# A change to a kernel

A Trainium2 kernel in Tile for eight cores. Each change is traced through the code before it is run; then its result is given, and at the end why.

## The inputs

From the reference program:

~~~python
kernel_name = 'mk_adaln_d1_jaxref_r4_0a29e5'
_drawn_inputs = setup_float32
def setup_float32(seed: int=0):
    np.random.seed(seed)
    _w = jnp.asarray
    def _L0_attn_setup():
        import jax, jax.numpy as jnp
        import numpy as np
        B, C, L = (64, 128, 1024)
        key = jax.random.key(0)
        x = jax.random.normal(key, (B, C, L), dtype=jnp.float32)
        return {'x': x}
    _L0_attn_in = _L0_attn_setup()
    def _L0_ffn_setup():
        import jax, jax.numpy as jnp
        import numpy as np
        D_MODEL = 1024
        D_FF = 2752
        key = jax.random.key(0)
        k1, k2, k3, k4 = jax.random.split(key, 4)
        x = jax.random.normal(k1, (2, 512, D_MODEL), dtype=jnp.float32)
        W_gate = jax.random.normal(k2, (D_FF, D_MODEL), dtype=jnp.float32) * D_MODEL ** (-0.5)
        W_up = jax.random.normal(k3, (D_FF, D_MODEL), dtype=jnp.float32) * D_MODEL ** (-0.5)
        W_down = jax.random.normal(k4, (D_MODEL, D_FF), dtype=jnp.float32) * D_FF ** (-0.5)
        return {'x': x, 'W_gate': W_gate, 'W_up': W_up, 'W_down': W_down}
    _L0_ffn_in = _L0_ffn_setup()
    _L0_c = _w((lambda *s: np.random.randn(*s).astype(np.float32) * 0.05)(2, 1024))
    _L0_wmod = _w((lambda *s: np.random.randn(*s).astype(np.float32) * 0.05)(1024, 6 * 1024) * 1024 ** (-0.5))
    _d = {'L0_attn_x': _L0_attn_in['x'], 'L0_ffn_W_gate': _L0_ffn_in['W_gate'], 'L0_ffn_W_up': _L0_ffn_in['W_up'], 'L0_ffn_W_down': _L0_ffn_in['W_down'], 'L0_c': _L0_c, 'L0_wmod': _L0_wmod}
    _x0 = _d['L0_attn_x']
    _d['L0_attn_x'] = jax.random.normal(jax.random.fold_in(jax.random.key(0), 1), (2, 2048, 1024), dtype=_x0.dtype)
    del _x0
    return _d
def setup_float32(seed=0):
    import zlib
    import numpy as np
    out = dict(_drawn_inputs(seed))
    spreads = {}
    factors = {}
    for name, (base, spread) in spreads.items():
        noise = np.random.default_rng([zlib.crc32(name.encode()), seed]).standard_normal(out[name].shape)
        drawn = base * np.exp(spread * noise) if base else spread * noise
        out[name] = jnp.asarray(drawn.astype(out[name].dtype))
    for name, factor in factors.items():
        out[name] = (out[name] * factor).astype(out[name].dtype)
    return out
def setup_inputs():
    return {k: jnp.asarray(v).astype(jnp.bfloat16) for k, v in setup_float32(0).items()}
~~~

## The kernel

This version passes the check below.

~~~python
import numpy as np
import concourse.bass as bass
import concourse.tile as tile
from concourse import mybir
from concourse.masks import make_identity
from concourse.replica_groups import get_cc_xor_peer_info
ALL = ("core_a", "core_b", "hbm")
BF = mybir.dt.bfloat16
F32 = mybir.dt.float32
ACTF = mybir.ActivationFunctionType
ALU = mybir.AluOpType
GROUPS = [list(range(8))]
NB = 8
NJ = 21
LEFT = 64
CHUNKS = [[0, 1], [2, 3, 4], [5, 6, 7, 8, 9], [10, 11, 12, 13, 14], [15, 16, 17, 18, 19, 20, 21]]
WDCH = [list(range(0, 11)), list(range(11, 22))]
def input_shard_spec():
    return {
        "L0_attn_x": (None, ALL, None),
        "L0_ffn_W_gate": (None, ALL),
        "L0_ffn_W_up": (None, ALL),
        "L0_ffn_W_down": (ALL, None),
    }
def kernel(tc, ins, outs):
    nc = tc.nc
    x_d = ins["L0_attn_x"]
    wg_d = ins["L0_ffn_W_gate"]
    wu_d = ins["L0_ffn_W_up"]
    wd_d = ins["L0_ffn_W_down"]
    c_d = ins["L0_c"]
    wm_d = ins["L0_wmod"]
    out = outs[0]
    sel_d = nc.inline_tensor(np.kron(np.eye(2), np.tile(np.eye(5), (8, 1))).astype(np.float32), name="sel_tab")
    hl_d = nc.inline_tensor(np.kron(np.eye(8), np.tile(np.eye(2), (2, 1))).astype(np.float32), name="hl_tab")
    big = tc.tile_pool(name="big", bufs=1)
    per = tc.tile_pool(name="per", bufs=1)
    wrk = tc.tile_pool(name="wrk", bufs=3)
    with big as big, per as per, wrk as wrk, tc.tile_pool(name="drp", bufs=1, space=bass.MemoryType.DRAM) as drp:
        A0 = 0
        B0 = 45056
        C0 = B0 + 47104
        D0 = C0 + 22528
        E0 = D0 + 5120
        F0 = E0 + 8192
        H20 = F0 + 11008
        X10 = H20 + 8192
        XK0 = X10 + 8192
        def tl(pool, shape, dt, name, **k):
            return pool.tile(shape, dt, name=name, **k)
        ch_cols = [sum(256 if j < NJ else 128 for j in ch) for ch in CHUNKS]
        ch_off = [A0, A0 + 8192, A0 + 20480, B0, B0 + 20480]
        st_off = [0, 1024, 2560, 5120, 7680]
        V, SC, GP, PE = nc.vector, nc.scalar, nc.gpsimd, nc.tensor
        SC.preload_act_table_set("natural_log_exp_and_others")
        c_sb = tl(per, [16, 128], BF, "c_sb")
        SC.dma_start(c_sb[:], c_d[:, :].rearrange("b (k p) -> (b k) p", p=128))
        sel = tl(per, [80, 10], F32, "sel")
        hl = tl(per, [32, 16], F32, "hl")
        selb = tl(per, [80, 10], BF, "selb")
        SC.dma_start(sel[:], sel_d[:, :])
        SC.dma_start(hl[:], hl_d[:, :])
        pid = nc.sync.partition_id()
        xs = tl(big, [128, 4, 1024], BF, "xs", offset=B0)
        for i in (0, 2, 1, 3):
            nc.sync.dma_start(xs[:, i, :], x_d[i // 2, (i % 2) * 128:(i % 2 + 1) * 128, :])
        wm = [tl(big, [128, 8, 384], BF, f"wm{h}", offset=B0 + 8192 + 6144 * h) for h in range(2)]
        def load_wm(h):
            for u in range(2):
                nc.sync.dma_start(
                    wm[h][:, 4 * u:4 * u + 4, :],
                    wm_d[512 * u:512 * (u + 1), bass.ds(pid * 384 + 3072 * h, 384)].rearrange("(k p) c -> p k c", p=128))
        NE = 5
        wgu_e = [tl(big, [128, NE * 128], BF, f"w_e{u}", offset=D0 + 2560 * u) for u in range(2)]
        LN = NJ - 2 * NE
        LR = NJ - NE
        w_c1 = [tl(big, [128, NE * 4, 32], BF, f"w_c1{u}", offset=B0 + 20480 + 1280 * u) for u in range(2)]
        w_lt = [tl(big, [128, LN * 4, 32], BF, f"w_lt{u}", offset=B0 + 23040 + 2816 * u) for u in range(2)]
        w_lf = [tl(big, [128, 2, 32], BF, f"w_lf{u}", offset=B0 + 28672 + 128 * u) for u in range(2)]
        wd_e = tl(big, [128, 4, NE * 32], BF, "wd_e", offset=C0 + 12288)
        wd_r = tl(big, [128, 4, LR * 32], BF, "wd_r", offset=C0 + 12288 + 1280)
        wd_lf = tl(big, [64, 4, 32], BF, "wd_lf", offset=C0 + 12288 + 5376)
        def load_early(j0, j1):
            for w_sb, w_d in zip(wgu_e, (wg_d, wu_d)):
                v = w_d[0:NE * 128, :].rearrange("(p j) d -> p j d", j=NE)
                nc.sync.dma_start(w_sb[:, j0 * 128:j1 * 128].rearrange("p (j d) -> p j d", d=128), v[:, j0:j1, :])
        def load_squares(w_sb, w_d, j0, j1):
            v = w_d[NE * 128:NJ * 128, :].rearrange("(h r) d -> h r d", h=32)
            for i in range(4):
                nc.sync.dma_start(w_sb[32 * i:32 * i + 32], v[:, 4 * (j0 - NE):4 * (j1 - NE), 32 * i:32 * i + 32])
        def load_late():
            for w_sb, w_d in zip(w_c1, (wg_d, wu_d)):
                load_squares(w_sb, w_d, NE, 2 * NE)
            for w_sb, w_f, w_d in zip(w_lt, w_lf, (wg_d, wu_d)):
                load_squares(w_sb, w_d, 2 * NE, NJ)
                v = w_d[NJ * 128:2752, :].rearrange("(n h) d -> h n d", h=32)
                for i in range(4):
                    nc.sync.dma_start(w_f[32 * i:32 * i + 32], v[:, :, 32 * i:32 * i + 32])
            for i in range(4):
                for w_sb, o, n in ((wd_e, 0, NE * 32), (wd_r, NE * 128, LR * 32)):
                    nc.sync.dma_start(w_sb[32 * i:32 * i + 32], wd_d[:, o + n * i:o + n * (i + 1)].rearrange("(q a) f -> a q f", a=32))
            for i in range(2):
                nc.sync.dma_start(wd_lf[32 * i:32 * i + 32],
                                  wd_d[:, 2688 + 32 * i:2720 + 32 * i].rearrange("(q a) f -> a q f", a=32))
        load_wm(0)
        load_early(0, NE)
        load_wm(1)
        ident = tl(per, [128, 128], BF, "ident")
        make_identity(nc, ident[:])
        oh = tl(per, [128, 64], BF, "oh")
        V.memset(oh[:], 0.0)
        V.memset(oh[:, 31:32], 1.0)
        ones = tl(per, [128, 128], BF, "ones")
        V.memset(ones[:], 1.0 / 1024.0)
        cst = tl(per, [128, 4, 128], BF, "cst")
        V.memset(cst[:], 0.0)
        for g in range(4):
            V.memset(cst[32 * g:32 * g + 32, g, :], 1.0 / 32.0)
        idf = tl(per, [128, 128], F32, "idf")
        make_identity(nc, idf[:])
        cse = tl(per, [128, 4, 128], BF, "cse")
        GP.memset(cse[:], 0.0)
        msk = tl(per, [128, 2], F32, "msk")
        for g in range(4):
            q = slice(32 * g, 32 * g + 32)
            GP.tensor_copy(cse[q, g, :].rearrange("p (r c) -> p r c", c=32),
                           ident[q, 32 * g:32 * g + 32].rearrange("p (r c) -> p r c", r=1).to_broadcast([32, 4, 32]))
            GP.tensor_scalar(msk[q, 0:1], ident[q, 32 * g + g // 2:32 * g + g // 2 + 1], -1.0, None, op0=ALU.mult)
            GP.tensor_copy(msk[q, 1:2], ident[q, 32 * g + 2 + g // 2:32 * g + 3 + g // 2])
        epst = tl(per, [128, 1], F32, "epst")
        V.memset(epst[:], 1e-5)
        stage = [tl(big, [128, ch_cols[i]], BF, f"stage{i}", offset=F0 + st_off[i]) for i in range(5)]
        stage_d = [tl(per, [128, 11, 128], BF, f"stage_d{i}") for i in range(2)]
        V.memset(stage_d[1][:, 10, :], 0.0)
        x1T = tl(big, [128, NB, 512], BF, "x1T", offset=X10)
        h2 = tl(big, [128, NB, 512], BF, "h2", offset=H20)
        strow = tl(big, [128, 2, 256], BF, "strow", offset=B0 + 36864)
        K1 = tl(per, [128, 3, 8], F32, "K1")
        K2 = tl(per, [128, 3, 8], F32, "K2")
        K3 = tl(per, [128, 3, 8], F32, "K3")
        K4 = tl(per, [128, 3, 8], F32, "K4")
        GP.memset(K2[:, 2, :], 0.0)
        GP.memset(K3[:, 0, :], 0.0)
        def first_chunk(i, alloc, evac):
            pt = alloc([128, 1024], BF, "ptw")
            for n, (j, u) in enumerate((j, u) for j in CHUNKS[i] for u in range(2)):
                PE.transpose(pt[:, 128 * n:128 * n + 128], wgu_e[u][:, j * 128:(j + 1) * 128], ident[:])
            evac(stage[i][:], pt[:, 0:ch_cols[i]])
        def turn_w(i):
            js = [j for j in CHUNKS[i] if j < NJ]
            src = w_c1 if i == 2 else w_lt
            o = js[0] - (NE if i == 2 else 2 * NE)
            dst = stage[i][:, 0:len(js) * 256].rearrange("p (j u h n) -> p j u n h", u=2, n=4, h=32)
            for u in range(2):
                for q in range(len(js)):
                    V.transpose(dst[:, q, u], src[u][:, 4 * (o + q):4 * (o + q) + 4, :])
            if len(js) < len(CHUNKS[i]):
                for u in range(2):
                    V.transpose(stage[i][:, len(js) * 256 + 64 * u:len(js) * 256 + 64 * u + 64],
                                w_lf[u][:].rearrange("p n d -> p (n d)"))
        def turn_wd(js):
            for j in js:
                if j < NE:
                    V.transpose(stage_d[j // 11][:, j % 11, :], wd_e[:].rearrange("p q (h j) -> p j q h", j=NE)[:, j])
                elif j < NJ:
                    V.transpose(stage_d[j // 11][:, j % 11, :],
                                wd_r[:].rearrange("p q (h j n) -> p j q h n", h=8, n=4)[:, j - NE])
                else:
                    V.transpose(stage_d[j // 11][0:LEFT, j % 11, :], wd_lf[:].rearrange("p q h -> p (q h)"))
        wgu = [None] * 5
        def send_chunk(i):
            wgu[i] = tl(big, [128, 8, ch_cols[i]], BF, f"wgu{i}", offset=ch_off[i])
            with tc.collective(replica_groups=GROUPS, shared_outs=[wgu[i][:]], sems=1, stream=f"w{i % 2}") as cc:
                inc = cc.remote_dma_broadcast_einops(wgu[i][:], stage[i][:], remote_sem=cc.sems[0], repeat="R p f -> S p R f")
                cc.wait_inc(cc.sems[0], inc, acquire=[wgu[i][:]])
        psA = tc.tile_pool(name="psA", bufs=1, space=bass.MemoryType.PSUM)
        ET = mybir.EngineType
        sched = tc.manual_schedule(engines={ET.PE, ET.DVE, ET.Activation})
        sched.__enter__()
        with psA as ps:
            def trt(shape, dt, name):
                return tl(ps, shape, dt, name, tag="tr", bufs=2)
            def rowt(name):
                return tl(ps, [128, 512], F32, name, tag="row", bufs=2)
            def xbt(name):
                return tl(ps, [128, 512], F32, name, tag="xb", bufs=4)
            z = tl(big, [128, 4, 1024], BF, "z", offset=B0 + 20480)
            mv = tl(per, [128, 4, 2], F32, "mv")
            rs = tl(per, [128, 4], F32, "rs")
            junk = tl(big, [128, 1024], BF, "junk", offset=C0 + 20480)
            nm = tl(per, [128, 2], F32, "nm")
            qaa = tl(big, [128, 2, 1024], BF, "qaa", offset=C0)
            qab = tl(big, [128, 2, 1024], BF, "qab", offset=C0 + 4096)
            qbb = tl(big, [128, 2, 1024], BF, "qbb", offset=C0 + 8192)
            st = [tl(per, [128, 2, 6], F32, f"st{i}") for i in range(4)]
            def bn(i, h):
                V.bn_stats(st[i][:, h, :], xs[:, i, 512 * h:512 * (h + 1)])
            def aggr(i):
                V.bn_aggr(mv[:, i, :], st[i][:].rearrange("p a b -> p (a b)"))
            def rstd(i, sc=1.0):
                SC.activation(rs[:, i:i + 1], mv[:, i, 1:2], ACTF.Ln, bias=epst[:], scale=sc)
                SC.activation(rs[:, i:i + 1], rs[:, i:i + 1], ACTF.Exp, scale=-0.5)
            def zap(i):
                V.tensor_scalar(z[:, i, :], xs[:, i, :], mv[:, i, 0:1], rs[:, i:i + 1], op0=ALU.subtract, op1=ALU.mult)
            sp = xbt("sp")
            seen = [0]
            def tsum(q, t, src):
                for g in range(4):
                    PE.matmul(sp[32 * g:32 * g + 32, 0:256], oh[:, 31 - q:63 - q], src[:, t, 256 * g:256 * (g + 1)],
                              start=(seen[0] == 0), stop=(seen[0] == 9), tile_position=(0, 32 * g), skip_group_check=True)
                seen[0] += 1
            cT = tl(per, [128, 16], F32, "cT")
            th = tl(per, [128, 16], F32, "th")
            scT = tl(per, [128, 2, 16], BF, "scT")
            ps_c = trt([128, 16], BF, "ps_c")
            PE.transpose(ps_c[:], c_sb[:], ident[0:16, 0:16])
            bn(0, 0)
            bn(0, 1)
            aggr(0)
            SC.activation(junk[:], xs[:, 2, :], ACTF.Copy, accum_out=nm[:, 0:1])
            rstd(0)
            SC.activation(th[:], ps_c[:], ACTF.Exp, scale=-1.0)
            bn(1, 0)
            V.tensor_scalar(nm[:, 1:2], nm[:, 0:1], -1.0 / 1024.0, None, op0=ALU.mult)
            V.tensor_scalar(mv[:, 2, 0:1], nm[:, 0:1], 1.0 / 1024.0, None, op0=ALU.mult)
            SC.activation(junk[:], xs[:, 2, :], ACTF.Square, bias=nm[:, 1:2], accum_out=mv[:, 2, 1:2])
            bn(1, 1)
            aggr(1)
            V.tensor_copy(cT[:], ps_c[:])
            GP.tensor_scalar(th[:], th[:], 1.0, None, op0=ALU.add)
            zap(0)
            V.reciprocal(th[:], th[:])
            GP.tensor_tensor(th[:], th[:], cT[:], op=ALU.mult)
            GP.tensor_copy(scT[:, 0, :], th[:])
            GP.tensor_tensor(scT[:, 1, :], th[:], scT[:, 0, :], op=ALU.subtract)
            rstd(2, 1.0 / 1024.0)
            rstd(1)
            bn(3, 0)
            zap(2)
            GP.tensor_tensor(qbb[:, 0, :], z[:, 2, :], z[:, 2, :], op=ALU.mult)
            bn(3, 1)
            aggr(3)
            zap(1)
            SC.activation(qaa[:, 0, :], z[:, 0, :], ACTF.Square)
            rstd(3)
            SC.activation(qaa[:, 1, :], z[:, 1, :], ACTF.Square)
            V.tensor_tensor(qab[:, 0, :], z[:, 0, :], z[:, 2, :], op=ALU.mult)
            zap(3)
            V.tensor_tensor(qab[:, 1, :], z[:, 1, :], z[:, 3, :], op=ALU.mult)
            SA, CA, GA = range(3)
            scv = scT[:].rearrange("p u (b k) -> p (u b) k", k=8)
            def mod_rows(h):
                pm = rowt(f"pm{h}")
                for k in range(8):
                    PE.matmul(pm[0:4, 0:384], scv[:, :, k], wm[h][:, k, :], start=(k == 0), stop=(k == 7))
                row = tl(per, [4, 384], F32, f"modrow{h}")
                SC.copy(row[:], pm[0:4, 0:384])
                G = tl(per, [32, 384], F32, f"modG{h}")
                with tc.collective(replica_groups=GROUPS, shared_outs=[G[:]], sems=1, stream=f"mod{h}") as cc:
                    inc = cc.remote_dma_broadcast_einops(G[:], row[:], remote_sem=cc.sems[0], repeat="R b f -> S (R b) f")
                    cc.wait_inc(cc.sems[0], inc, acquire=[G[:]])
                return G
            def mod_mm(h, G, alloc):
                pc = alloc(f"pc{h}")[:, 0:48].rearrange("p (j c) -> p j c", j=3)
                for j in range(3):
                    PE.matmul(pc[:, j, :], G[:, j * 128:(j + 1) * 128], hl[:], start=True, stop=True)
                return pc
            def mod_take(h, pc):
                m = tl(per, [128, 2, 3, 8], F32, f"mod{h}")
                for b in range(2):
                    V.tensor_copy(
                        m[:, b].rearrange("p c k -> p (c k)").rearrange("p (r j) -> p r j", j=3),
                        pc.rearrange("p j (r b) -> p b r j", b=2)[:, b])
                return m
            za, zb = z[:, 0:2, :], z[:, 2:4, :]
            warm = trt([128, 512], F32, "warm")
            for _ in range(44):
                PE.matmul(warm[:, 0:128], ident[:], ident[:], start=True, stop=True)
            QAA, QAB, QBB, QZA, QZB = range(5)
            tsum(QZA, 0, za)
            tsum(QZB, 0, zb)
            G0 = mod_rows(0)
            V.tensor_tensor(qbb[:, 1, :], z[:, 3, :], z[:, 3, :], op=ALU.mult)
            tsum(QAA, 0, qaa)
            tsum(QAB, 0, qab)
            tsum(QZA, 1, za)
            tsum(QAA, 1, qaa)
            tsum(QZB, 1, zb)
            tsum(QBB, 0, qbb)
            tsum(QAB, 1, qab)
            tsum(QBB, 1, qbb)
            SC.copy(strow[:, 0, :], sp[:, 0:256])
            V.tensor_tensor(strow[:, 1, :], sp[:, 0:256], strow[:, 0, :], op=ALU.subtract)
            stG = [tl(big, [80, 512], BF, f"stG{x}", offset=E0 + 1024 * x) for x in range(2)]
            with tc.collective(replica_groups=GROUPS, shared_outs=[q[:] for q in stG], sems=1, stream="stat") as cc:
                inc = 0
                for g in range(4):
                    inc += cc.remote_dma_broadcast_einops(
                        stG[g // 2][40 * (g % 2):40 * (g % 2) + 40, :], strow[32 * g:32 * g + 5].rearrange("p u f -> p (u f)"),
                        remote_sem=cc.sems[0], repeat="R q f -> S (R q) f")
                cc.wait_inc(cc.sems[0], inc, acquire=[q[:] for q in stG])
            for i in range(2):
                first_chunk(i, lambda sh, dt, nm: tl(ps, sh, dt, nm, tag="xb", bufs=4), SC.copy)
            V.tensor_copy(selb[:], sel[:])
            send_chunk(0)
            def clamp(eng, dst, src, shape):
                m = tl(wrk, shape, F32, "cl_m", tag="cl_m")
                s = tl(wrk, shape, F32, "cl_s", tag="cl_s")
                eng.scalar_tensor_tensor(m[:], src, -1.0, src, op0=ALU.mult, op1=ALU.max)
                eng.tensor_scalar(m[:], m[:], 0.25, None, op0=ALU.max)
                eng.tensor_scalar(s[:], src, 0.0, 2.0, op0=ALU.is_ge, op1=ALU.mult)
                eng.scalar_tensor_tensor(dst, s[:], -1.0, m[:], op0=ALU.add, op1=ALU.mult)
            NP = 4
            dg = tl(big, [128, 2, NB, 128], BF, "dg", offset=B0 + 8192)
            xb = [None] * NB
            def base_x(k):
                xb[k] = trt([128, 512], F32, f"xb{k}") if k in (7, 3) else (rowt if k in (4, 5) else xbt)(f"xb{k}")
                for i in range(4):
                    PE.matmul(xb[k][:, i * 128:(i + 1) * 128], xs[:, i, k * 128:(k + 1) * 128], ident[:], start=(i == 0), stop=False,
                              skip_group_check=True)
            def base_g(k):
                for b in range(2):
                    PE.matmul(xb[k][:, 256 * b:256 * (b + 1)], dg[:, b, k, :], hT[:, k, 256 * b:256 * (b + 1)], start=False,
                              stop=(k >= 6), skip_group_check=True)
            ptz = {}
            def z_tr(blk):
                pt = trt([128, 2, 512], BF, "ptz")
                for u in range(2):
                    for i in range(4):
                        PE.transpose(pt[:, u, i * 128:(i + 1) * 128], z[:, i, (blk + u) * 128:(blk + u + 1) * 128], ident[:])
                ptz[blk] = pt
            mod = mod_take(0, mod_mm(0, G0, rowt))
            z_tr(6)
            z_tr(0)
            A1 = tl(per, [128, 2, 8], F32, "A1")
            V.tensor_scalar(A1[:], mod[:, :, CA, :], 1.0, None, op0=ALU.add)
            g1 = tl(per, [128, 2, 8], F32, "g1")
            gg = tl(per, [128, 2, 8], F32, "gg")
            clamp(V, g1[:], mod[:, :, GA, :], [128, 2, 8])
            V.tensor_scalar(gg[:], g1[:], 2.0, None, op0=ALU.mult)
            Aa, Ab, sa_, sb_ = A1[:, 0, :], A1[:, 1, :], mod[:, 0, SA, :], mod[:, 1, SA, :]
            GP.tensor_tensor(K1[:, 0, :], Aa, Aa, op=ALU.mult)
            GP.tensor_tensor(K1[:, 1, :], Aa, Ab, op=ALU.mult)
            GP.tensor_tensor(K1[:, 2, :], Ab, Ab, op=ALU.mult)
            GP.tensor_tensor(K2[:, 1, :], Aa, sb_, op=ALU.mult)
            GP.tensor_tensor(K3[:, 1, :], Ab, sa_, op=ALU.mult)
            hT = tl(big, [128, NB, 512], BF, "hT", offset=B0 + 28672)
            Dt = tl(big, [128, NB, 256], BF, "Dt", offset=C0 + 12288)
            def h_blocks(blk, eng, mid=None, pre=False):
                if blk not in ptz:
                    z_tr(blk)
                pt = ptz[blk]
                if pre:
                    mid()
                    mid = None
                for u in range(2):
                    k = blk + u
                    for b in range(2):
                        hs = slice(256 * b, 256 * b + 256)
                        if eng is SC:
                            SC.activation(hT[:, k, hs], pt[:, u, hs], ACTF.Identity,
                                          bias=mod[:, b, SA, k:k + 1], scale=A1[:, b, k:k + 1])
                        else:
                            V.tensor_scalar(hT[:, k, hs], pt[:, u, hs], A1[:, b, k:k + 1], mod[:, b, SA, k:k + 1],
                                            op0=ALU.mult, op1=ALU.add)
                    if u == 0 and mid is not None:
                        mid()
            def dmake(k):
                V.tensor_tensor(Dt[:, k, :], hT[:, k, 256:512], hT[:, k, 0:256], op=ALU.subtract)
            def dgmake(eng, k):
                for b in range(2):
                    eng.tensor_scalar(dg[:, b, k, :], ident[:], gg[:, b, k:k + 1], None, op0=ALU.mult)
            V.scalar_tensor_tensor(K2[:, 0, :], Aa, 2.0, sa_, op0=ALU.mult, op1=ALU.mult)
            V.scalar_tensor_tensor(K3[:, 2, :], Ab, 2.0, sb_, op0=ALU.mult, op1=ALU.mult)
            V.scalar_tensor_tensor(K4[:, 0, :], sa_, 2048.0, sa_, op0=ALU.mult, op1=ALU.mult)
            V.scalar_tensor_tensor(K4[:, 1, :], sa_, 2048.0, sb_, op0=ALU.mult, op1=ALU.mult)
            V.scalar_tensor_tensor(K4[:, 2, :], sb_, 2048.0, sb_, op0=ALU.mult, op1=ALU.mult)
            h_blocks(6, SC)
            h_blocks(0, V)
            G1 = mod_rows(1)
            send_chunk(1)
            for k in range(4):
                dgmake(GP, k)
            for k in (6, 7):
                GP.tensor_tensor(Dt[:, k, :], hT[:, k, 256:512], hT[:, k, 0:256], op=ALU.subtract)
            def dg1(b, k):
                V.tensor_scalar(dg[:, b, k, :], ident[:], gg[:, b, k:k + 1], None, op0=ALU.mult)
            ps_q = rowt("ps_q")[:, 0:40].rearrange("p (q k) -> p q k", k=8)
            E = tl(per, [128, 2, 2, 8], F32, "E")
            h_blocks(2, SC)
            for x in range(2):
                for w in range(2):
                    for u in range(2):
                        PE.matmul(ps_q[:, :, 4 * x + w:4 * x + w + 3:2].rearrange("p q i -> p i q"),
                                  stG[x][:, 256 * u + 128 * w:256 * u + 128 * w + 128], selb[:], start=(u == 0), stop=(u == 1))
            T = tl(per, [128, 3, 3, 8], F32, "T")
            S3 = tl(per, [128, 3, 8], F32, "S3")
            M = tl(per, [128, 2, 8], F32, "M")
            A2 = tl(per, [128, 2, 8], F32, "A2")
            AS = tl(per, [128, 8, 32], BF, "AS")
            GP.memset(AS[:], 0.0)
            SB, CB, GB = range(3)
            kap = tl(per, [128, 2, 8], F32, "kap")
            V.tensor_tensor(T[:, 0], ps_q[:, 0:3, :], K1[:], op=ALU.mult)
            for t, (q, K) in enumerate(((QZA, K2), (QZB, K3))):
                V.tensor_tensor(T[:, 1 + t], K[:], ps_q[:, q:q + 1, :].to_broadcast([128, 3, 8]), op=ALU.mult)
            V.tensor_tensor(T[:, 0], T[:, 0], K4[:], op=ALU.add)
            V.tensor_tensor(T[:, 1], T[:, 1], T[:, 2], op=ALU.add)
            dg1(0, 6)
            V.tensor_tensor(S3[:], T[:, 0], T[:, 1], op=ALU.add)
            dg1(1, 6)
            V.tensor_tensor(M[:], S3[:, 0:2, :], S3[:, 1:3, :], op=ALU.max)
            dg1(0, 7)
            V.tensor_tensor(E[:, 0], S3[:, 0:2, :], M[:], op=ALU.subtract)
            V.tensor_tensor(E[:, 1], S3[:, 1:3, :], M[:], op=ALU.subtract)
            h_blocks(4, SC, lambda: SC.activation(E[:], E[:], ACTF.Exp, scale=float(2048.0 ** -0.5)), True)
            for k in (4, 5):
                GP.tensor_tensor(Dt[:, k, :], hT[:, k, 256:512], hT[:, k, 0:256], op=ALU.subtract)
            for k in (0, 1):
                base_x(k)
                base_g(k)
            dg1(1, 7)
            for k in (6, 2):
                base_x(k)
                base_g(k)
            pc1 = mod_mm(1, G1, rowt)
            base_x(7)
            base_g(7)
            dmake(0)
            dmake(1)
            V.tensor_tensor(M[:], E[:, 0], E[:, 1], op=ALU.add)
            dg1(0, 4)
            V.reciprocal(M[:], M[:])
            dg1(1, 4)
            base_x(4)
            base_g(4)
            V.tensor_tensor(M[:], M[:], g1[:], op=ALU.mult)
            dmake(2)
            V.tensor_tensor(kap[:, 0, :], E[:, 1, 0, :], M[:, 0, :], op=ALU.mult)
            V.scalar_tensor_tensor(kap[:, 1, :], E[:, 0, 1, :], -1.0, M[:, 1, :], op0=ALU.mult, op1=ALU.mult)
            dk = tl(big, [128, 2, 6, 128], BF, "dk", offset=C0)
            def dkmake(k):
                for b in range(2):
                    V.tensor_scalar(dk[:, b, k, :], ident[:], kap[:, b, k:k + 1], None, op0=ALU.mult)
            def kapply(k):
                for b in range(2):
                    PE.matmul(xb[k][:, 256 * b:256 * (b + 1)], dk[:, b, k, :], Dt[:, k, :], start=False, stop=True,
                              skip_group_check=True)
                SC.copy(x1T[:, k, :], xb[k][:])
            def stt(k):
                for b in range(2):
                    V.scalar_tensor_tensor(x1T[:, k, 256 * b:256 * (b + 1)], Dt[:, k, :], kap[:, b, k:k + 1],
                                           xb[k][:, 256 * b:256 * (b + 1)], op0=ALU.mult, op1=ALU.add)
            sqs = {k: tl(big, [128, 512], BF, f"sq{k}", offset=C0 + 4096 + 1024 * k) for k in range(8)}
            def square(eng, k):
                if eng is SC:
                    SC.activation(sqs[k][:], x1T[:, k, :], ACTF.Square)
                else:
                    eng.tensor_tensor(sqs[k][:], x1T[:, k, :], x1T[:, k, :], op=ALU.mult)
            sumn = [0]
            def sums(w, k):
                src = (x1T[:, k, :], sqs[k][:])[w]
                for g in range(4):
                    PE.matmul(ps_s[0][32 * g:32 * g + 32, 128 * w:128 * w + 128], ones[:, 0:32], src[:, 128 * g:128 * g + 128],
                              start=(sumn[0] == 0), stop=(sumn[0] == 2 * NB - 1), tile_position=(0, 32 * g), skip_group_check=True)
                sumn[0] += 1
            a2x = tl(big, [128, NB, 512], BF, "a2x", offset=B0 + 37888)
            def scale(k):
                for b in range(2):
                    hs = slice(256 * b, 256 * b + 256)
                    V.tensor_scalar(a2x[:, k, hs], x1T[:, k, hs], A2[:, b, k:k + 1], None, op0=ALU.mult)
            korder = [0, 1, 6, 2, 3, 4, 5, 7]
            def raw(k):
                for g in range(4):
                    PE.matmul(pr[g][:], wgu[0][:, k, 128 * g:128 * (g + 1)], a2x[:, k, :], start=(k == korder[0]), stop=False,
                              skip_group_check=True)
            dkmake(0)
            kapply(0)
            square(GP, 0)
            dkmake(1)
            kapply(1)
            square(GP, 1)
            dmake(3)
            for k in (5, 3):
                if k == 5:
                    dg1(0, 5)
                    dg1(1, 5)
                base_x(k)
                base_g(k)
            mod2 = mod_take(1, pc1)
            dkmake(2)
            kapply(2)
            V.tensor_scalar(A2[:], mod2[:, :, CB, :], 1.0, None, op0=ALU.add)
            dkmake(3)
            kapply(3)
            scale(0)
            pr = [xbt(f"pr{g}") for g in range(4)]
            stt(6)
            dkmake(4)
            dkmake(5)
            square(SC, 6)
            raw(0)
            kapply(4)
            kapply(5)
            scale(1)
            raw(1)
            V.tensor_copy(AS[:, :, 0:2].rearrange("p k b -> p b k"), A2[:])
            V.tensor_copy(AS[:, :, 2:4].rearrange("p k b -> p b k"), mod2[:, :, SB, :])
            square(SC, 2)
            stt(7)
            scale(6)
            square(SC, 4)
            ps_s = [rowt("ps_s")]
            for k in (0, 1, 2, 3):
                sums(0, k)
            for k in (0, 6):
                sums(1, k)
            square(V, 3)
            square(SC, 7)
            square(V, 5)
            raw(6)
            scale(2)
            scale(3)
            for w, k in ((0, 6), (1, 1), (0, 4), (1, 3), (0, 5), (0, 7), (1, 2), (1, 4), (1, 5), (1, 7)):
                sums(w, k)
            raw(2)
            scale(4)
            scale(5)
            scale(7)
            load_late()
            mean = tl(big, [128, 512], BF, "mean", offset=C0 + 18432)
            rst = tl(big, [128, 512], BF, "rst", offset=C0 + 19456)
            Rm = tl(big, [128, 512], BF, "Rm", offset=C0 + 20480)
            msq = tl(per, [128, 128], F32, "msq")
            sgm = tl(per, [128, 128], F32, "sgm")
            r0 = tl(per, [128, 128], F32, "r0")
            sml = tl(per, [128, 3, 128], BF, "sml")
            def spread(alloc, nm_, table, i):
                pb = alloc(nm_)
                for g in range(4):
                    PE.matmul(pb[:, 128 * g:128 * g + 128], table[:, g, :], sml[:, i, :],
                              start=(g == 0), stop=(g == 3), skip_group_check=True)
                return pb
            def trf(n):
                return trt([128, 512], F32, n)
            def xm(k):
                V.tensor_tensor(h2[:, k, :], x1T[:, k, :], mean[:], op=ALU.subtract)
            SC.activation(msq[:], ps_s[0][:, 0:128], ACTF.Square)
            V.tensor_copy(sml[:, 0, :], ps_s[0][:, 0:128])
            V.tensor_tensor(msq[:], ps_s[0][:, 128:256], msq[:], op=ALU.subtract)
            V.tensor_scalar(r0[:], ps_s[0][:, 0:128], msk[:, 0:1], None, op0=ALU.mult)
            SC.activation(msq[:], msq[:], ACTF.Ln, bias=epst[:])
            SC.activation(sml[:, 1, :], msq[:], ACTF.Exp, scale=-0.5)
            SC.activation(sgm[:], msq[:], ACTF.Exp, scale=0.5)
            pb0 = spread(rowt, "ps_b0", cst, 0)
            SC.copy(mean[:], pb0[:])
            raw(3)
            V.scalar_tensor_tensor(sml[:, 2, :], sgm[:], msk[:, 1:2], r0[:], op0=ALU.mult, op1=ALU.add)
            pas = trt([128, 128], F32, "pas")
            for k in range(NB):
                for g in range(4):
                    PE.matmul(pas[32 * g:32 * g + 32, :], AS[:, k, :], wgu[0][:, k, 128 * g:128 * (g + 1)],
                              start=(k == 0), stop=(k == NB - 1), tile_position=(0, 32 * g), skip_group_check=True)
            pb1 = spread(trf, "ps_b1", cst, 1)
            SC.copy(rst[:], pb1[:])
            asb = tl(per, [128, 128], BF, "asb")
            SC.copy(asb[:], pas[:])
            raw(4)
            xm(0)
            pbr = spread(trf, "ps_br", cse, 2)
            SC.copy(Rm[:], pbr[:])
            raw(5)
            xm(1)
            raw(7)
            for g in range(4):
                PE.matmul(pr[g][:], asb[32 * g:32 * g + 32, :], Rm[32 * g:32 * g + 32, :], start=False, stop=True,
                          tile_position=(32 * g, 0), skip_group_check=True)
            g2 = tl(per, [128, 2, 8], F32, "g2")
            g2r = tl(per, [16, 128], F32, "g2r")
            gbd = drp.tile([2, 1024], F32, name="gbd")
            def aff(k):
                V.tensor_scalar(h2[:, k, 0:256], h2[:, k, 0:256], A2[:, 0, k:k + 1], mod2[:, 0, SB, k:k + 1], op0=ALU.mult, op1=ALU.add)
            for k in range(2, 6):
                xm(k)
            for k in range(NB):
                V.tensor_tensor(h2[:, k, :], h2[:, k, :], rst[:], op=ALU.mult)
                SC.activation(h2[:, k, 256:512], h2[:, k, 256:512], ACTF.Identity, bias=mod2[:, 1, SB, k:k + 1], scale=A2[:, 1, k:k + 1])
                if k:
                    aff(k - 1)
                if k < 2:
                    xm(k + 6)
            aff(NB - 1)
            turn_w(2)
            send_chunk(2)
            actvs = [tl(big, [128, 12, 512], BF, "actv0", offset=C0), tl(big, [128, 10, 512], BF, "actv1", offset=C0 + 12288)]
            def actv(j):
                return actvs[0][:, j, :] if j < 12 else actvs[1][:, j - 12, :]
            for j in range(2):
                tg = tl(wrk, [128, 512], F32, "tg", tag="tg", bufs=2)
                V.tensor_tensor(tg[:], pr[2 * j][:], rst[:], op=ALU.mult)
                sg = tl(wrk, [128, 512], BF, "sg", tag="t512", bufs=5)
                SC.activation(sg[:], tg[:], ACTF.Silu)
                tu = tl(wrk, [128, 512], F32, "tg", tag="tg", bufs=2)
                V.tensor_tensor(tu[:], pr[2 * j + 1][:], rst[:], op=ALU.mult)
                V.tensor_tensor(actv(j), tu[:], sg[:], op=ALU.mult)
        psB = tc.tile_pool(name="psB", bufs=1, space=bass.MemoryType.PSUM, reuse_waits="tile")
        with psB as ps:
            nmm = [0]
            tags = [("mc", 2), ("mc", 2), ("mb", 2), ("mb", 2)] + [("ma", 4)] * 4
            for tg_, bf_ in (("ma", 4), ("mb", 2), ("mc", 2)):
                tl(ps, [128, 512], F32, f"{tg_}_first", tag=tg_, bufs=bf_)
            def mmt(name, shape=(128, 512), dt=F32):
                tag, bufs = tags[nmm[0] % 8]
                nmm[0] += 1
                return tl(ps, list(shape), dt, name, tag=tag, bufs=bufs)
            x1k = tl(big, [128, 4, 1024], BF, "x1k", offset=XK0)
            def residual(t):
                pt = mmt(f"ptx{t}", (128, 1024), BF)
                for blk in range(NB):
                    PE.transpose(pt[:, blk * 128:(blk + 1) * 128], x1T[:, blk, t * 128:(t + 1) * 128], ident[:])
                (SC.copy, V.tensor_copy)[t % 2](x1k[:, t, :], pt[:])
            def wcol(j):
                for i, ch in enumerate(CHUNKS):
                    if j in ch:
                        return wgu[i], (j - ch[0]) * 256
            gb = tl(big, [128, 2, 1024], F32, "gb", offset=E0)
            def gate_rows():
                pgt = mmt("pgt", (16, 128))
                PE.matmul(pgt[:], g2[:].rearrange("p b k -> p (b k)"), idf[:], start=True, stop=True)
                V.tensor_copy(g2r[:], pgt[:])
                nc.sync.dma_start(gbd[:].rearrange("b (k p) -> (b k) p", p=128), g2r[:])
                for b in range(2):
                    nc.sync.dma_start(gb[:, b, :], gbd[b:b + 1, :].to_broadcast([128, 1024]))
            extra = {4: [lambda: residual(0), lambda: residual(1)], 5: [lambda: residual(2), lambda: residual(3)],
                     3: [lambda: turn_w(3), lambda: send_chunk(3)],
                     6: [lambda: turn_w(4), lambda: send_chunk(4)],
                     8: [lambda: turn_wd(range(0, 6))], 9: [lambda: turn_wd(range(6, 11))],
                     10: [lambda: turn_wd(range(11, 17))], 11: [lambda: turn_wd(range(17, 22))],
                     12: [lambda: clamp(V, g2[:], mod2[:, :, GB, :], [128, 2, 8])], 13: [gate_rows]}
            groups = [[j] for j in range(2, NJ)]
            for grp in groups:
                pg = {}
                for j in grp:
                    pg[j] = (mmt("pg"), mmt("pu"))
                for r in range(NB):
                    for j in grp:
                        wt, o = wcol(j)
                        PE.matmul(pg[j][0][:], wt[:, r, o:o + 128], h2[:, r, :], start=(r == 0), stop=(r == 7))
                        PE.matmul(pg[j][1][:], wt[:, r, o + 128:o + 256], h2[:, r, :], start=(r == 0), stop=(r == 7))
                for j in grp:
                    sg = tl(wrk, [128, 512], BF, "sg", tag="t512", bufs=5)
                    SC.activation(sg[:], pg[j][0][:], ACTF.Silu)
                    V.tensor_tensor(actv(j), pg[j][1][:], sg[:], op=ALU.mult)
                for f in extra.get(grp[-1], ()):
                    f()
            V.memset(actv(21)[64:128], 0.0)
            wt, o = wcol(21)
            pl = mmt("pl")
            for r in range(NB):
                PE.matmul(pl[:], wt[:, r, o:o + 128], h2[:, r, :], start=(r == 0), stop=(r == 7))
            sg = tl(wrk, [128, 512], BF, "sg", tag="t512", bufs=5)
            up = tl(wrk, [64, 512], BF, "up", tag="up", bufs=1)
            SC.activation(sg[0:64, :], pl[0:64, :], ACTF.Silu)
            SC.copy(up[:], pl[64:128, :])
            V.tensor_tensor(actv(21)[0:64], up[:], sg[0:64, :], op=ALU.mult)
            wd = [tl(big, [128, 8, 11, 128], BF, f"wd{i}", offset=A0 + 22528 * i) for i in range(2)]
            with tc.collective(replica_groups=GROUPS, shared_outs=[wd[0][:], wd[1][:]], sems=2, stream="wd") as cc:
                incs = []
                for i in range(2):
                    incs.append(cc.remote_dma_broadcast_einops(
                        wd[i][:].rearrange("p r a b -> p r (a b)"), stage_d[i][:].rearrange("p a b -> p (a b)"),
                        remote_sem=cc.sems[i], repeat="R p f -> S p R f"))
                for i in range(2):
                    cc.wait_inc(cc.sems[i], incs[i], acquire=[wd[i][:]])
            pieces = [(t, h * 512, 512) for t in range(4) for h in range(2)]
            pieces = pieces[:-1] + [(3, 512, 256), (3, 768, 256)]
            obs = []
            off = 0
            for t, d0_, w in pieces:
                b = t // 2
                ds = slice(d0_, d0_ + w)
                po = mmt("po")
                for j in range(22):
                    PE.matmul(po[:, 0:w], actv(j)[:, t * 128:(t + 1) * 128],
                              wd[j // 11][:, d0_ // 128:(d0_ + w) // 128, j % 11, :], start=(j == 0), stop=(j == 21))
                ob = tl(big, [128, w], BF, f"ob{len(obs)}", offset=F0 + off)
                off += 2 * w
                tmp = tl(wrk, [128, 512], BF, "tmp", tag="t512", bufs=5)
                V.tensor_tensor(tmp[:, 0:w], po[:, 0:w], gb[:, b, ds], op=ALU.mult)
                V.tensor_tensor(ob[:], tmp[:, 0:w], x1k[:, t, ds], op=ALU.add)
                obs.append(ob)
            sched.__exit__(None, None, None)
            rec_off = [B0 + 7168 * i for i in range(6)] + [H20, X10, X10 + 3584]
            recs = [tl(big, [128, 7, w], BF, f"rec{i}", offset=rec_off[i]) for i, (_, _, w) in enumerate(pieces)]
            with tc.collective(replica_groups=GROUPS, shared_outs=[q[:] for q in recs], sems=len(recs), stream="out") as cc:
                for arm in tc.SwitchCoreId(engines=[ET.Pool, ET.SP], n=128):
                    rank = arm.logical % 8
                    chip = arm.logical - rank
                    if rank:
                        peer = get_cc_xor_peer_info(arm.logical, rank)
                        for i, ob in enumerate(obs):
                            cc.remote_dma(recs[i][:, rank - 1, :], ob[:], remote_sem=cc.sems[i], pid=peer.peer_pid,
                                          routing_id=peer.peer_routing_id, dma_engine_mask=peer.peer_dma_mask)
                    else:
                        cc.wait_entry_barrier(synchronizes=[])
                        inc = sum(get_cc_xor_peer_info(chip + q, q).peer_dma_mask.bit_count() for q in range(1, 8))
                        for i, (t, d0_, w) in enumerate(pieces):
                            ov = out[t // 2].rearrange("(r t p) d -> t p r d", r=8, t=2)[t % 2][:, :, d0_:d0_ + w]
                            cc.wait_inc(cc.sems[i], inc, acquire=[recs[i][:]])
                            nc.sync.dma_start(ov[:, 0, :], obs[i][:])
                            nc.sync.dma_start(ov[:, 1:8, :], recs[i][:])
~~~

## The check

Each version is built for the chip and then run in the instruction-level simulator with its race detector on. The run must end, and the outputs must be finite and agree with the reference within bounds. A version can fail by a data race, a semaphore race, a deadlock, NaN or inf, wrong values, a read of memory that it has not written, or a refusal by the build. The simulator fills memory that was never written with NaN and refuses most reads of bytes that still belong to an earlier tile. Tile gives a tile its slot at its first write; tiles of one tag take their slots in the order in which the code first writes them, while other ready work may be reordered; a deadlock over slots is found when the kernel is built.

## Change 1, to the kernel above

~~~diff
--- before.py
+++ after.py
@@ -145,7 +145,7 @@
             pt = alloc([128, 1024], BF, "ptw")
             for n, (j, u) in enumerate((j, u) for j in CHUNKS[i] for u in range(2)):
                 PE.transpose(pt[:, 128 * n:128 * n + 128], wgu_e[u][:, j * 128:(j + 1) * 128], ident[:])
-            evac(stage[i][:], pt[:, 0:ch_cols[i]])
+            return lambda: evac(stage[i][:], pt[:, 0:ch_cols[i]])
         def turn_w(i):
             js = [j for j in CHUNKS[i] if j < NJ]
             src = w_c1 if i == 2 else w_lt
@@ -249,10 +249,13 @@
             V.tensor_tensor(qab[:, 1, :], z[:, 1, :], z[:, 3, :], op=ALU.mult)
             SA, CA, GA = range(3)
             scv = scT[:].rearrange("p u (b k) -> p (u b) k", k=8)
-            def mod_rows(h):
-                pm = rowt(f"pm{h}")
-                for k in range(8):
+            def mod_part(h, pm, k0, k1):
+                pm = rowt(f"pm{h}") if pm is None else pm
+                for k in range(k0, k1):
                     PE.matmul(pm[0:4, 0:384], scv[:, :, k], wm[h][:, k, :], start=(k == 0), stop=(k == 7))
+                return pm
+            def mod_rows(h, pm=None, k0=0):
+                pm = mod_part(h, pm, k0, 8)
                 row = tl(per, [4, 384], F32, f"modrow{h}")
                 SC.copy(row[:], pm[0:4, 0:384])
                 G = tl(per, [32, 384], F32, f"modG{h}")
@@ -299,8 +302,8 @@
                         stG[g // 2][40 * (g % 2):40 * (g % 2) + 40, :], strow[32 * g:32 * g + 5].rearrange("p u f -> p (u f)"),
                         remote_sem=cc.sems[0], repeat="R q f -> S (R q) f")
                 cc.wait_inc(cc.sems[0], inc, acquire=[q[:] for q in stG])
-            for i in range(2):
-                first_chunk(i, lambda sh, dt, nm: tl(ps, sh, dt, nm, tag="xb", bufs=4), SC.copy)
+            ev0, ev1 = [first_chunk(i, lambda sh, dt, nm: tl(ps, sh, dt, nm, tag="xb", bufs=4), SC.copy) for i in range(2)]
+            ev0()
             V.tensor_copy(selb[:], sel[:])
             send_chunk(0)
             def clamp(eng, dst, src, shape):
@@ -346,25 +349,20 @@
             GP.tensor_tensor(K3[:, 1, :], Ab, sa_, op=ALU.mult)
             hT = tl(big, [128, NB, 512], BF, "hT", offset=B0 + 28672)
             Dt = tl(big, [128, NB, 256], BF, "Dt", offset=C0 + 12288)
-            def h_blocks(blk, eng, mid=None, pre=False):
+            def h_half(blk, u, eng=SC):
                 if blk not in ptz:
                     z_tr(blk)
-                pt = ptz[blk]
-                if pre:
-                    mid()
-                    mid = None
+                pt, k = ptz[blk], blk + u
+                for b in range(2):
+                    hs = slice(256 * b, 256 * b + 256)
+                    if eng is SC:
+                        SC.activation(hT[:, k, hs], pt[:, u, hs], ACTF.Identity, bias=mod[:, b, SA, k:k + 1], scale=A1[:, b, k:k + 1])
+                    else:
+                        V.tensor_scalar(hT[:, k, hs], pt[:, u, hs], A1[:, b, k:k + 1], mod[:, b, SA, k:k + 1],
+                                        op0=ALU.mult, op1=ALU.add)
+            def h_blocks(blk, eng):
                 for u in range(2):
-                    k = blk + u
-                    for b in range(2):
-                        hs = slice(256 * b, 256 * b + 256)
-                        if eng is SC:
-                            SC.activation(hT[:, k, hs], pt[:, u, hs], ACTF.Identity,
-                                          bias=mod[:, b, SA, k:k + 1], scale=A1[:, b, k:k + 1])
-                        else:
-                            V.tensor_scalar(hT[:, k, hs], pt[:, u, hs], A1[:, b, k:k + 1], mod[:, b, SA, k:k + 1],
-                                            op0=ALU.mult, op1=ALU.add)
-                    if u == 0 and mid is not None:
-                        mid()
+                    h_half(blk, u, eng)
             def dmake(k):
                 V.tensor_tensor(Dt[:, k, :], hT[:, k, 256:512], hT[:, k, 0:256], op=ALU.subtract)
             def dgmake(eng, k):
@@ -377,8 +375,7 @@
             V.scalar_tensor_tensor(K4[:, 2, :], sb_, 2048.0, sb_, op0=ALU.mult, op1=ALU.mult)
             h_blocks(6, SC)
             h_blocks(0, V)
-            G1 = mod_rows(1)
-            send_chunk(1)
+            pm1 = mod_part(1, None, 0, 5)
             for k in range(4):
                 dgmake(GP, k)
             for k in (6, 7):
@@ -387,12 +384,13 @@
                 V.tensor_scalar(dg[:, b, k, :], ident[:], gg[:, b, k:k + 1], None, op0=ALU.mult)
             ps_q = rowt("ps_q")[:, 0:40].rearrange("p (q k) -> p q k", k=8)
             E = tl(per, [128, 2, 2, 8], F32, "E")
-            h_blocks(2, SC)
             for x in range(2):
                 for w in range(2):
                     for u in range(2):
                         PE.matmul(ps_q[:, :, 4 * x + w:4 * x + w + 3:2].rearrange("p q i -> p i q"),
                                   stG[x][:, 256 * u + 128 * w:256 * u + 128 * w + 128], selb[:], start=(u == 0), stop=(u == 1))
+            G1 = mod_rows(1, pm1, 5)
+            h_half(2, 0)
             T = tl(per, [128, 3, 3, 8], F32, "T")
             S3 = tl(per, [128, 3, 8], F32, "S3")
             M = tl(per, [128, 2, 8], F32, "M")
@@ -413,7 +411,9 @@
             dg1(0, 7)
             V.tensor_tensor(E[:, 0], S3[:, 0:2, :], M[:], op=ALU.subtract)
             V.tensor_tensor(E[:, 1], S3[:, 1:3, :], M[:], op=ALU.subtract)
-            h_blocks(4, SC, lambda: SC.activation(E[:], E[:], ACTF.Exp, scale=float(2048.0 ** -0.5)), True)
+            SC.activation(E[:], E[:], ACTF.Exp, scale=float(2048.0 ** -0.5))
+            h_half(2, 1)
+            h_blocks(4, SC)
             for k in (4, 5):
                 GP.tensor_tensor(Dt[:, k, :], hT[:, k, 256:512], hT[:, k, 0:256], op=ALU.subtract)
             for k in (0, 1):
@@ -487,6 +487,8 @@
                     dg1(1, 5)
                 base_x(k)
                 base_g(k)
+            ev1()
+            send_chunk(1)
             mod2 = mod_take(1, pc1)
             dkmake(2)
             kapply(2)
~~~

### Trace

1. Hunks in order.
 - `first_chunk` now returns a lambda for its evacuation instead of performing it. This touches a PSUM `ptw` tile (tag "xb", 4 bufs) and `stage[i]`.
 - `mod_rows` is split into `mod_part(h, pm, k0, k1)` and a tail. This touches tag "row" (2 bufs), `scv` and `wm[h]`.
 - Both chunks are transposed as before. `ev0()` runs at once and `ev1` is kept.
 - `h_blocks` is split into `h_half`, and `mid`/`pre` disappear. This touches tag "tr" (2 bufs) and `hT`.
 - `G1 = mod_rows(1)` and `send_chunk(1)` are replaced by `pm1 = mod_part(1, None, 0, 5)`.
 - `h_blocks(2, SC)` leaves its place before the `ps_q` matmuls. After them come `G1 = mod_rows(1, pm1, 5)` and `h_half(2, 0)`.
 - The Exp on `E` becomes a plain line, followed by `h_half(2, 1)` and `h_blocks(4, SC)`.
 - `ev1()` and `send_chunk(1)` come after the `for k in (5, 3)` loop, before `mod_take(1, pc1)`.

2. Names and closures. `ev0, ev1 = [first_chunk(i, ...) for i in range(2)]` gives two lambdas. Each holds its own `i`, `pt` and `evac`, because those are locals of one call of `first_chunk`. `ev0` copies 512 columns and `ev1` 768, out of a 1024-column BF tile, which is 2048 bytes or one bank. ScalarE may read PSUM in any dtype and writes SBUF here, so the operands are legal.

3. `mod_part` accumulation. The first call runs k = 0..4 with start at k = 0. The second, inside `mod_rows(1, pm1, 5)`, runs k = 5, 6, 7 with stop at 7. Between them run the eight `ps_q` matmuls, four of them with start=True. Could those clear the bits of `pm1`? The Trainium skill's PSUM page says a first matmul clears the bits only of the bank and quadrants it writes. `pm1` and `ps_q` are separate live "row" tiles of a full bank each (512 F32), so the partial sum survives.

4. "row" first writes: `pm0`, `pc0`, `pm1`, `ps_q`, `pc1`, `xb4`, `xb5`, `ps_s`, then `ps_b0`. The order is as before.
 - `pm1` needs `pm0`, released by the `modrow0` copy.
 - `ps_q` needs `pc0`, released by `mod_take(0, ...)`, earlier on VectorE.
 - `pc1` needs `pm1`, released by `SC.copy(row[:], pm[0:4, 0:384])`, which now comes after the `ps_q` matmuls. That copy needs only k = 7, already ahead of `pc1` on TensorE.
 - `xb5` needs `pc1`, released by `mod_take` on VectorE, written later than `base_x(5)`. VectorE work before it is `dkmake(0)`, `dkmake(1)`, `dmake(3)` and `dg1`, and none of it reads `xb5`.

 The row tag makes progress.

5. "tr" first writes: `ps_c`, `warm`, `ptz[6]`, `ptz[0]`, `ptz[2]`, `ptz[4]`, `xb7`, `xb3`, `pas`, `ps_b1`, `ps_br`. `ptz[2]` takes the slot of `ptz[6]`, whose ScalarE readers are in `h_blocks(6, SC)`. `ptz[4]` takes the slot of `ptz[0]`, read by VectorE in `h_blocks(0, V)`. `xb7` takes that of `ptz[2]`, whose last reader is `h_half(2, 1)`, behind the Exp. The Exp needs `E` from VectorE, which needs `ps_q`. All of those precede `base_x(7)` on TensorE, so no cycle arises here.

6. `hT` reads. `base_g(2)` reads blocks 2 and 3 only after both halves are written in code order, and `dmake(2)` comes after too. Dropping `mid` loses no dependence: Exp still follows both writes of `E` and precedes `M = E[:,0] + E[:,1]`.

7. "xb", four slots. `base_x` uses `trt` for k in (7, 3), `rowt` for (4, 5), and `xbt` for 0, 1, 6, 2. First writes in order:
 - `sp` → slot 0
 - `ptw` of chunk 0 → slot 1
 - `ptw` of chunk 1 → slot 2
 - `xb0` → slot 3
 - `xb1` → slot 0, released when both `strow` lines have read `sp`
 - `xb6` → slot 1, released by `ev0`
 - `xb2` → needs a seventh allocation.

 Which slot can `xb2` take? The holders at that point are chunk 1's `ptw`, `xb0`, `xb1` and `xb6`.

8. Who releases each of them? `xb0` is released by `SC.copy(x1T[:, k, :], xb[k][:])` in `kapply(0)`; `xb1` by the same copy in `kapply(1)`; `xb6` by `stt(6)`, later still. Chunk 1's `ptw` is released by `ev1()`, which stands after `kapply(0)`, `kapply(1)`, `base_x(5)` and `base_x(3)`. Before the change that copy stood right after the transposes, ahead of every `base_x`, so slot 2 was free in time. Now five tiles want to be live in four slots.

9. Could a later release on another engine still arrive, as it did for `xb5` in step 4? TensorE order is `base_x(0)`, `base_x(1)`, `base_x(6)`, `base_x(2)`, `pc1`, `base_x(7)`, `base_x(4)`, then the matmuls of `kapply(0)`. So `base_x(2)` stands before `kapply(0)` on TensorE.
 ScalarE order is `h_blocks(4, SC)`, the copy of `kapply(0)`, the copy of `kapply(1)`, then `ev1`. The `kapply(0)` copy reads `xb0` after the `dk` matmuls.
 The chain is: `base_x(2)` waits for `ev1`; `ev1` is behind the `kapply(0)` copy on ScalarE; that copy waits for the `kapply(0)` matmuls; those are behind `base_x(2)` on TensorE. Taking `xb0`'s slot instead closes the same loop directly, through the `kapply(0)` copy.

10. Could `ev1` be hoisted, since its inputs were ready long before? `tc.manual_schedule(engines={ET.PE, ET.DVE, ET.Activation})` was entered before this code and is left only after the output pieces. By its name and engine list, it holds those three engines to the written order, so neither `ev1` nor `base_x(2)` moves past its neighbours. The body of that call is not printed, and this is the only assumption in the chain. The skill's PSUM page gives the ScalarE queue as strict FIFO and says matmuls start and complete in program order, so the hardware does not break the cycle either.

11. Remaining places. `send_chunk(1)` follows `ev1` and broadcasts `stage[1]` into `wgu[1]`, at byte 8192 of region A with 8·768·2 = 12288 bytes per partition, ending at 20480 where `wgu[2]`'s region begins. Its first use is at j = 2, far later. The stream "w1" order, chunk 1 then chunk 3, is unchanged.

12. Weighing. The numeric changes and the row and tr tags close. The xb tag does not: moving the evacuation of chunk 1 behind `kapply(0)` leaves `xb2` without a slot until work queued behind it has run. The cycle depends on no timing and would be found over slots at build. Forecast: deadlock.

Verdict before the run: it deadlocks (chance of passing: 6 in 100).

### Result

The version deadlocked.

~~~text
concourse.bass_interp.DeadlockException: Deadlock detected!
Tile w_lf0_128 (needed by I-783, InstDMACopy from kernel.py::98) is waiting for a slot of tag 'offset=73728 bytes=128 bufs=1 align_bytes=32' of pool 'big' (bufs=1); live tiles on the bytes of that tag's free slots: hT_431.
Tile w_lf1_129 (needed by I-791, InstDMACopy from kernel.py::98) is waiting for a slot of tag 'offset=73856 bytes=128 bufs=1 align_bytes=32' of pool 'big' (bufs=1); live tiles on the bytes of that tag's free slots: hT_431.
Tile wd_e_130 (needed by I-795, InstDMACopy from kernel.py::101) is waiting for a slot of tag 'offset=104448 bytes=1280 bufs=1 align_bytes=32' of pool 'big' (bufs=1); live tiles on the bytes of that tag's free slots: Dt_432.
Tile wd_r_131 (needed by I-796, InstDMACopy from kernel.py::101) is waiting for a slot of tag 'offset=105728 bytes=4096 bufs=1 align_bytes=32' of pool 'big' (bufs=1); live tiles on the bytes of that tag's free slots: Dt_432.
Tile xb2_553 (needed by I-554, InstMatmult from kernel.py::322) is waiting for a slot of tag 'xb' of pool 'psA' (bufs=4); all of that tag's slots are held by ptw_374, xb0_531, xb1_538, xb6_546.
Tile wd0_1490 (needed by I-1493, InstRemoteDMABroadcastHostgenTriggerAnt from kernel.py::669) is waiting for a slot of tag 'offset=0 bytes=22528 bufs=1 align_bytes=32' of pool 'big' (bufs=1); live tiles on the bytes of that tag's free slots: wgu0_383, wgu1_628, wgu2_938.
Tile wd1_1491 (needed by I-1493, InstRemoteDMABroadcastHostgenTriggerAnt from kernel.py::669) is waiting for a slot of tag 'offset=22528 bytes=22528 bufs=1 align_bytes=32' of pool 'big' (bufs=1); live tiles on the bytes of that tag's free slots: wgu2_938.
If the tiles on a line above must be live at the same time, raise bufs= for their tag or give some of them another tag.
If tiles on the same bytes must be live at the same time, give one of them other bytes, for example with offset= or a larger ring window.
[cut]
~~~

## Trying a fix

Steps 7 to 9 found it: `xb2_553`, needed by I-554, waits on tag `xb` (bufs=4), held by `ptw_374` (chunk 1, awaiting `ev1()`), `xb0_531`, `xb1_538` and `xb6_546`. The copy alone must precede `kapply(0)` on ScalarE; the Exp can stay ahead and the send late.

~~~diff
--- before.py
+++ after.py
@@ -415,4 +415,5 @@
             h_half(2, 1)
             h_blocks(4, SC)
+            ev1()
             for k in (4, 5):
                 GP.tensor_tensor(Dt[:, k, :], hT[:, k, 256:512], hT[:, k, 0:256], op=ALU.subtract)
@@ -488,5 +489,4 @@
                 base_x(k)
                 base_g(k)
-            ev1()
             send_chunk(1)
             mod2 = mod_take(1, pc1)
~~~

On ScalarE `ev1()` now follows `h_blocks(4, SC)`, whose inputs come from TensorE work before `base_x(0)`. It frees the slot of `ptw_374` with no need of `base_x(2)`, so `xb2` gets it. The later `pr` tiles find `xb0`, `xb1`, `xb6` and `xb2` released. `stage[1]` is filled well before its send, and `wgu[1]` shares its bytes only with the late `wd` tiles. The remaining risk is a fault hidden in the reordered collectives, which seems small. Chance of passing: 90 in 100.

The patched version passed the check.

The pass confirms that the slot is free in time; the patched version was not run on a chip. The collectives are not reordered: `mod_rows(1)` still stands ahead of `send_chunk(1)`, and both only stand later than before. Of the `wd` tiles only `wd[0]` shares bytes with `wgu[1]`. The patch cures the fault and gives up only the late place of the chunk 1 copy, now ahead of `kapply(0)`. "The copy alone must precede `kapply(0)` on ScalarE" is too strict: the `ptw` tile could also be evacuated on VectorE, as `residual` does for odd `t`. After `h_half(2, 1)` is another possible place.

## Why change 1 failed

A tag with `bufs=4` gives a fifth live tile no slot until one of the four has had its last use, and that use may not wait, through the held orders of the engines and the data dependences, for the waiting write or work behind it. The rule comes from the code and the message. Before the change `evac` ran right after the transposes, ahead of every `base_x`. The build stops while the instructions are being ordered, so no program exists and nothing reaches a chip.

The trace in hindsight. The forecast was right. Steps 7 to 9 decided it, and the holders they count are those reported. Step 6 is false in "`base_g(2)` reads blocks 2 and 3": it reads `hT[:, k, ...]` with k = 2 alone, both column halves, which `h_half(2, 0)` writes; block 3 is read by `base_g(3)`. The cycle does not rest on this. Step 10 rested on the unprinted body of `tc.manual_schedule`, taken to hold the three engines to the written order; the reported deadlock and the pass of the patched version, which moves only the `ev1()` line, agree with that. No second fault showed.

To carry over. When a PSUM evacuation is postponed under a manually ordered schedule, count the live tiles of its tag up to the new place, and check that each new tile finds a slot whose release does not wait, through the held orders of the engines and the data dependences, for work behind that tile's first write.
